# A change to a kernel

A Trainium2 kernel in raw Bass. Each change is traced through the code before it is run; then its result is given, and at the end why.

## The inputs

From the reference program:

~~~python
kernel_name = 'mk_adaln_d1_jaxref_r4_555c22'
~~~

The reference program's inputs, by name, type and shape:

~~~text
L0_attn_x: float32 [4, 512, 512]
L0_attn_Wq: float32 [512, 2048]
L0_attn_bq: float32 [2048]
L0_attn_Wk: float32 [512, 2048]
L0_attn_bk: float32 [2048]
L0_attn_Wv: float32 [512, 2048]
L0_attn_bv: float32 [2048]
L0_attn_Wo: float32 [2048, 512]
L0_attn_bo: float32 [512]
L0_ffn_gate_weight: float32 [8, 512]
L0_ffn_w_gate: float32 [8, 352, 512]
L0_ffn_w_up: float32 [8, 352, 512]
L0_ffn_w_down: float32 [8, 512, 352]
L0_ffn_sw_gate: float32 [704, 512]
L0_ffn_sw_up: float32 [704, 512]
L0_ffn_sw_down: float32 [512, 704]
L0_c: float32 [4, 512]
L0_wmod: float32 [512, 3072]
~~~

## The kernel

This version passes the check below. Parts that the changes do not touch are left out, as marked.

~~~python
from contextlib import ExitStack
import numpy as np
import concourse.bass as bass
from concourse import mybir
F32 = mybir.dt.float32
F32R = mybir.dt.float32r
I32 = mybir.dt.int32
U32 = mybir.dt.uint32
ALU = mybir.AluOpType
ACT = mybir.ActivationFunctionType
AX_X = mybir.AxisListType.X
P = 128
D = 512
DC = D // P
B = 4
T = 512
TT = T // P
NT = B * TT
# ... lines 19 to 24 left out
E = 8
F = 352
FC = 3
# ... lines 28 to 30 left out
WE = 2 * DC * F + FC * D
NCH = 4 * NIT
CH = NX * WE // NCH
NSLOT = 2 * NT + E
NJ = 2 * NT + NSLOT
# ... lines 36 to 42 left out
S_PARTS = [(0, 1), (2,), (3,)]
# ... lines 44 to 48 left out
def coefficients():
    e, t, j = np.arange(E), np.arange(NT), np.arange(NSLOT)
    rows = {
# ... lines 52 to 63 left out
    flat = np.concatenate([np.asarray(rows[name], np.float32) for name, _ in COEFS])
    return np.ascontiguousarray(np.broadcast_to(flat, (P, COEF_W)))
def adaln_layer(nc, x, wq, bq, wk, bk, wv, bv, wo, bo, gate_t, wexp, c_t, wmod, ident_in, causal_in,
                tri_in, coef_in, out):
    ctx = ExitStack()
    with ctx:
        def sem(name):
            return ctx.enter_context(nc.semaphore(name))
        def sbuf(scope, name, shape, dt=F32):
            return scope.enter_context(nc.sbuf_tensor(name, shape, dt))
# ... lines 74 to 77 left out
        wx_hi_d = dram("experts_hi", (P, NX * WE))
        wx_lo_d = dram("experts_lo", (P, NX * WE))
        rows_d = dram("ffn_rows", (N + NSLOT * P, D))
        y_d = dram("slot_results", (NSLOT * P, D))
# ... lines 82 to 91 left out
        acc = sbuf(ctx, "acc", [P, NT, D])
# ... lines 93 to 100 left out
        acc_cols = acc[:, :, :].rearrange("p t d -> p (t d)")
        stage = [acc_cols[:, s * DC * D:(s + 1) * DC * D].rearrange("p (c n) -> p c n", c=DC) for s in range(3)]
        x_in = acc_cols[:, 3 * DC * D:4 * DC * D].rearrange("p (i n) -> p i n", i=TT)
        s12 = ExitStack()
# ... lines 105 to 109 left out
        s1 = ExitStack()
# ... lines 111 to 119 left out
        s1.close()
        s2 = ExitStack()
# ... lines 122 to 141 left out
        row_sum = sbuf(s2, "row_sum", [P, 2, TT])
        row_inv = sbuf(s2, "row_inv", [P, 2, TT])
        ch_raw = sbuf(s2, "ch_raw", [P, 2, CH])
        ch_hi = sbuf(s2, "ch_hi", [P, 2, CH], F32R)
        ch_lo = sbuf(s2, "ch_lo", [P, 2, CH], F32R)
# ... lines 147 to 154 stand in the diff
        gb_b = sbuf(s3, "gb_b", [P, B, D])
        xr = sbuf(s3, "xr", [P, 2, D])
        h2 = sbuf(s3, "h2", [P, 2, D])
        xin = sbuf(s3, "xin", [P, 2, D])
        xt_hi = sbuf(s3, "xt_hi", [P, 2, DC, P], F32R)
# ... lines 160 to 162 left out
        ht_hi = sbuf(s3, "ht_hi", [P, FC, P], F32R)
        ht_lo = sbuf(s3, "ht_lo", [P, FC, P], F32R)
        y_sb = sbuf(s3, "y_sb", [P, 2, D])
        bo_b = sbuf(s3, "bo_b", [P, D])
        g_raw = sbuf(s3, "g_raw", [P, DC, E])
# ... lines 168 to 173 stand in the diff
        sc = sbuf(s3, "sc", [P, NT, E])
        ra = sbuf(s3, "ra", [P, NT, E])
        rb = sbuf(s3, "rb", [P, NT, E])
        oh1 = sbuf(s3, "oh1", [P, NT, E])
        oh2 = sbuf(s3, "oh2", [P, NT, E])
# ... lines 179 to 185 left out
        top_w = sbuf(s3, "top_w", [P, 2, NT])
        pos_i = sbuf(s3, "pos_i", [P, 2, NT], U32)
        pos_r = sbuf(s3, "pos_r", [P, 2, NT], U32)
        j_le = sbuf(s3, "j_le", [P, NSLOT, E])
        j_eq = sbuf(s3, "j_eq", [P, NSLOT, E])
# ... lines 191 to 197 stand in the diff
            return a.rearrange(*dims[0:1], **dims[1]) if dims else a
        const_ld = sem("const_ld")
        stage_ld = [sem(f"stage_ld{s}") for s in range(3)]
        x_ld = sem("x_ld")
        silu_c = sem("silu_c")
# ... lines 203 to 264 left out
        c_chain = sem("c_chain")
        h2_scaled = sem("h2_scaled")
        g_hi_ok = sem("g_hi_ok")
        h2_ok = sem("h2_ok")
        h2_st = [sem("h2_st0"), sem("h2_st1")]
# ... lines 270 to 275 stand in the diff
        xt_ok = sem("xt_ok")
        gt_full = sem("gate_full")
        up_full = sem("up_full")
        silu_ok = sem("silu_ok")
        mid_ok = sem("mid_ok")
# ... lines 281 to 283 left out
        y_full = sem("y_full")
# ... lines 285 to 290 left out
        rt_sub = sem("rt_sub")
        rt_exp = sem("rt_exp")
        rt_hot = sem("rt_hot")
        rt_cnt = sem("rt_cnt")
        pos_ok = sem("pos_ok")
# ... lines 296 to 307 stand in the diff
            eng.wait_ge(const_ld, 6 * 16)
            for s, v in waits:
                eng.wait_ge(s, v)
        def walk_steps(eng, step):
            step(0, 0, True, False)
            with eng.Fori(0, HP - 1) as p:
# ... lines 314 to 324 left out
        out_t = out.rearrange("(t p) d -> p t d", p=P)
        rows_t = rows_d.rearrange("(t p) d -> p t d", p=P)
        y_t = y_d.rearrange("(t p) d -> p t d", p=P)
        q_v = q_d.rearrange("b j p t -> p b j t")
        loads = [("mod", 0), ("mod", 1)] + [("wq", g) for g in range(4)] + [("mod", m) for m in range(2, 6)]
        load_at = {what: i for i, what in enumerate(loads)}
# ... lines 331 to 338 left out
        def _(sp):
# ... lines 340 to 346 left out
            for i, (kind, m) in enumerate(loads[:-1]):
                if i >= 3:
                    was, k = loads[i - 3]
                    if was == "mod":
# ... lines 351 to 361 left out
            for a in range(0, NSLOT, 8):
                sp.dma_start(slots[:, a:a + 8, :],
                             zero[:, :].unsqueeze(1).to_broadcast([P, 8, D])).then_inc(zero_st, 16)
# ... lines 365 to 367 left out
            def q_rows(b, more):
                if more:
                    sp.wait_ge(tx_full, b * TT + TT)
                    sp.dma_start(x_in, x_t[:, bass.ds((b + 1) * TT, TT), :]).then_inc(x_ld, 16)
                for j in range(H):
                    sp.wait_ge(q_ev, b * H + (j + 1))
                    sp.dma_start(q_v[:, bass.ds(b, 1), j, :], q_out[:, j % 4, :].unsqueeze(1))\
# ... lines 375 to 380 left out
            with sp.Fori(0, B - 1) as b:
                q_rows(b, True)
            sp.wait_ge(mod_full, 3)
            i = len(loads) - 1
# ... lines 385 to 389 left out
            def load_q(p, b):
                sp.dma_start(q_raw[:, :, :], q_v[:, b, :, bass.ds(p * 64, 64)]).then_inc(q_ld, 16)
# ... lines 392 to 395 left out
            def step(p, b, first, last):
                n = p * B + b
                if not last:
                    sp.wait_ge(q_ok, n * 2 + 2)
                    load_q(p if b < B - 1 else p + 1, (b + 1) % B)
                if b == 1 and not (isinstance(p, int) and p == HP - 1):
                    nxt = (p + 1) * 2 * P
                    sp.wait_ge(wk_ok, p + 1)
                    sp.dma_start(wk_raw[:, :, :], wk_v[:, :, bass.ds(nxt, 2 * P)]).then_inc(wk_ld, 16)
                    sp.wait_ge(wv_ok, p + 1)
                    sp.dma_start(wv_raw[:, :, :], wv_v[:, :, bass.ds(nxt, 2 * P)]).then_inc(wv_ld, 16)
                    sp.wait_ge(wo_ok, p + 1)
                    sp.dma_start(wo_raw[:, :, :], wo_v[:, bass.ds((p + 1) * 2, 2), :]).then_inc(wo_ld, 16)
                for q in range(4):
                    c, s = n * 4 + q, q % 2
                    sp.wait_ge(ch_ok, c + 1)
                    sp.dma_start(wx_hi_d[:, bass.ds(c * CH, CH)], ch_hi[:, s, :].bitcast(F32)).then_inc(ch_st[s], 16)
                    sp.dma_start(wx_lo_d[:, bass.ds(c * CH, CH)], ch_lo[:, s, :].bitcast(F32)).then_inc(ch_st[s], 16)
                    if not (last and q >= 2):
                        sp.dma_start(ch_raw[:, s, :], wexp[:, bass.ds((c + 2) * CH, CH)]).then_inc(ch_ld[s], 16)
# ... lines 416 to 420 left out
            for i, dst in ((2, ga_b), (4, cb_b), (3, sb_b), (5, gb_b)):
# ... lines 422 to 428 left out
            def load_xr(t, s):
                sp.dma_start(xr[:, s, :].unsqueeze(1), x_t[:, bass.ds(t, 1), :]).then_inc(xr_ld[s], 16)
            def load_w(e, s):
                sp.dma_start(w_hi[:, s * WE:(s + 1) * WE].bitcast(F32), wx_hi_d[:, e * WE:(e + 1) * WE]).then_inc(w_ld[s], 16)
                sp.dma_start(w_lo[:, s * WE:(s + 1) * WE].bitcast(F32), wx_lo_d[:, e * WE:(e + 1) * WE]).then_inc(w_ld[s], 16)
            load_xr(0, 0)
            load_xr(1, 1)
            load_w(E, 0)
            load_w(E + 1, 1)
            def c_tile(t, i, more):
                s = i % 2
                sp.wait_ge(h2_ok, t + 1)
                sp.dma_start(rows_t[:, bass.ds(t, 1), :], h2[:, s, :].unsqueeze(1)).then_inc(h2_st[s], 16)
# ... lines 442 to 496 stand in the diff
                    for s in range(2):
                        with sp.If(load[s]):
                            sp.dma_start(w_hi[:, s * WE:(s + 1) * WE].bitcast(F32), wx_hi_d[:, bass.ds(nxt * WE, WE)])\
                              .then_inc(w_ld[s], 16)
                            sp.dma_start(w_lo[:, s * WE:(s + 1) * WE].bitcast(F32), wx_lo_d[:, bass.ds(nxt * WE, WE)])\
                              .then_inc(w_ld[s], 16)
                    if not (first and k == 0):
                        store_y(r - 1, (k + 1) % 2)
            def store_y(r, s):
                sp.wait_ge(y_ev, r + 1)
                sp.dma_start(y_t[:, bass.ds(r, 1), :], y_sb[:, s, :].unsqueeze(1)).then_inc(y_st[s], 16)
            routed(0, True, False)
            with sp.Fori(1, NSLOT // 2 - 1) as j:
                routed(j, False, False)
            routed(NSLOT // 2 - 1, False, True)
# ... lines 512 to 520 stand in the diff
        def _(pool):
            pool.memset(zero[:, :], 0.0).then_inc(zero_ok, 1)
            pool.memset(mh[:, :], -0.5).then_inc(mh_ok, 1)
            pool.wait_ge(mh_ok, 1)
            def seed(b):
                pool.wait_ge(ln_var, b + 1)
                pool.tensor_tensor(rs0[:, :], ve[:, :], mh[:, :], ALU.pow).then_inc(ln_seed, 1)
            seed(0)
            with pool.Fori(0, B - 1) as b:
                seed(b + 1)
            stage1_over(pool)
            pool.memset(acc[:, :, :], 0.0).then_inc(acc_ok, 1)
# ... lines 533 to 535 left out
            def run(what, base):
                for k, (raw, hi, lo, waits, done) in enumerate(what):
# ... lines 538 to 543 left out
            def base_of(p, b):
                done = 4 + sum(SPB[:b])
                if isinstance(p, int) and p == HP - 1 and b == B - 1:
# ... lines 547 to 553 left out
            def step(p, b, first, last):
# ... lines 555 to 557 left out
                for h in range(2):
                    if not last:
# ... lines 560 to 562 left out
                for q in range(4):
                    c, s = n * 4 + q, q % 2
                    waits = [(ch_ld[s], n * 32 + (q // 2 + 1) * 16)]
                    if not (first and q < 2):
# ... lines 567 to 569 left out
                at_end = isinstance(p, int) and p == HP - 1
                if b == 0:
                    waits = [(wo_ld, p * 16 + 16)]
                    if not first:
# ... lines 574 to 589 left out
            def c_tile(b, i, t):
                s = i % 2
                pool.wait_ge(c_var, t + 1)
                pool.tensor_tensor(rs0[:, s:s + 1], ve[:, s:s + 1], mh[:, s:s + 1], ALU.pow).then_inc(c_seed, 1)
                wait_apart(pool, (c_xn, t + 1))
                pool.tensor_tensor(h2[:, s, :].unsqueeze(1), h2[:, s, :].unsqueeze(1), cb_b[:, bass.ds(b, 1), :], ALU.mult)\
                    .then_inc(h2_scaled, 1)
                wait_apart(pool, (h2_scaled, t + 1))
                pool.tensor_tensor(h2[:, s, :].unsqueeze(1), h2[:, s, :].unsqueeze(1), sb_b[:, bass.ds(b, 1), :], ALU.add)\
                    .then_inc(h2_ok, 1)
            def add_y(t, n, s):
                wait_apart(pool, (y_gb, n + 1))
                pool.tensor_tensor(acc[:, bass.ds(t, 1), :], acc[:, bass.ds(t, 1), :], y_sb[:, s, :].unsqueeze(1),
                                   ALU.add).then_inc(y_add, 1)
            for t in range(TT):
                c_tile(0, t, t)
            def quad0(b, hidden, first):
                for i in range(TT):
                    n = b * TT + i
                    if hidden:
                        c_tile(b + 1, i, n + TT)
                    if not (first and i == 0):
                        add_y(n - 1, n - 1, (i + 1) % 2)
            quad0(0, True, True)
            with pool.Fori(1, B - 1) as b:
                quad0(b, True, False)
            quad0(B - 1, False, False)
            def scatter(t, k, count):
                pool.wait_ge(sc_ld[k], count)
# ... lines 619 to 625 stand in the diff
                    n = NT + b * TT + i
                    add_y((n - 1) % NT, n - 1, (i + 1) % 2)
                    if b in (1, 2):
                        if b == 1 and i == 0:
                            pool.wait_ge(pos_ok, 1)
                            pool.wait_ge(zero_st, 16 * (NSLOT // 8))
# ... lines 632 to 656 stand in the diff
            act.activation(c_silu[:, :, :], c_in[:, :, :], ACT.Silu).then_inc(silu_c, 1)
            for g in range(4):
                i = load_at["wq", g]
                act.wait_ge(stage_ld[i % 3], 16 * (i // 3 + 1))
                act.activation(wq_hi[:, :, g * D:(g + 1) * D], stage[i % 3], ACT.Copy).then_inc(wq_hi_ok, 1)
                if g == 0:
                    for i in range(TT):
                        act.wait_ge(hf_ok, i + 1)
                        act.activation(h_hi[:, :, i * P:(i + 1) * P], h_full[:, i % 2], ACT.Copy)\
                           .then_inc(hhi_ok, 1)
            def q_rows(b, more, first):
                for j in range(H):
                    act.wait_ge(q_full, b * H + (j + 1))
                    if not (first and j < 4):
# ... lines 671 to 673 left out
                    if more and j >= 11 and j < 15:
                        i = j - 11
                        wait_apart(act, (hf_ok, b * TT + (TT + i + 1)))
                        act.activation(h_hi[:, :, bass.ds((b + 1) * T + i * P, P)], h_full[:, i % 2],
                                       ACT.Copy).then_inc(hhi_ok, 1)
            q_rows(0, True, True)
            with act.Fori(1, B - 1) as b:
# ... lines 681 to 683 left out
            def k_part(p, n, h):
                wait_apart(act, (k_full, n * 2 + (h + 1)))
                act.activation(k_hi[:, h, :], bank[h][:, :], ACT.Identity,
                               bias=bk_c[:, bass.ds(p * 2 + h, 1)]).then_inc(k_hi_ok, 1)
            k_part(0, 0, 0)
            k_part(0, 0, 1)
            def step(p, b, first, last):
                n = p * B + b
                def exps(i):
                    h, rows = i // 3, S_PARTS[i % 3]
                    if i % 3 == 0 and not first:
                        act.wait_ge(pt_full, n * 6 + (3 * h - 3))
                    act.wait_ge(s_neg, n * 6 + (i + 1))
                    for r in rows:
                        at = ROW_AT[r] - ROW_AT[rows[0]]
                        ins = act.activation(prob[:, h, ROW_AT[r]:ROW_AT[r] + (r + 1) * P],
                                             bank[2 + i % 2][:, at:at + (r + 1) * P], ACT.Exp,
                                             bias=neg_max[:, h, r:r + 1], scale=SCALE,
                                             accum_out=row_sum[:, h, r:r + 1])
                    ins.then_inc(s_exp, 1)
                def v_part(g):
                    if g == 0 and not first:
                        act.wait_ge(o_full, n * 2)
                    act.wait_ge(v_full, n * 2 + (g + 1))
                    act.activation(v_hi[:, 2 * g:2 * g + 2, :], bank[g][:, :].rearrange("p (i n) -> p i n", i=2),
                                   ACT.Copy).then_inc(v_hi_ok, 1)
                def pt_part(h, g):
                    if g == 0 and not (first and h == 0):
                        act.wait_ge(o_full, n * 2 + h)
                    act.wait_ge(pt_full, n * 6 + (3 * h + g + 1))
                    act.activation(pt_hi[:, PT_AT[g]:PT_AT[g] + PT_LEN[g]], bank[4 + g % 2][:, 0:PT_LEN[g]],
                                   ACT.Copy).then_inc(pt_hi_ok, 1)
                def o_part(h):
                    free = [(wo_full, n * TT)] if h == 0 and not first else []
                    wait_apart(act, *free, (o_full, n * 2 + (h + 1)))
                    act.activation(o_hi[:, h, :], bank[6 + h][:, :], ACT.Identity,
                                   bias=bv_c[:, bass.ds(p * 2 + h, 1)]).then_inc(o_hi_ok, 1)
# ... lines 721 to 728 left out
                if not last:
# ... lines 730 to 735 left out
                if not last:
                    k_part(pn, n + 1, 1)
            walk_steps(act, step)
            act.wait_ge(wo_add, NIT * TT)
            def xt_part(n, s):
# ... lines 741 to 747 stand in the diff
                    ht_part(n - 1)
                if nxt:
# ... lines 750 to 755 stand in the diff
                act.wait_ge(ht_full, m + 1)
                for f in range(FC):
                    ins = act.activation(ht_hi[0:FK[f], f, :], bank[3][0:FK[f], f * P:(f + 1) * P], ACT.Copy)
                ins.then_inc(ht_hi_ok, 1)
            def y_part(m, s):
                act.wait_ge(y_full, m + 1)
# ... lines 762 to 794 stand in the diff
            def mm3(dst, terms):
                k, last = 0, 3 * len(terms) - 1
                for sh, sl, mh_, ml in terms:
                    for a, m in ((sh, mh_), (sh, ml), (sl, mh_)):
                        ins = pe.matmul(dst, a, m, start=(k == 0), stop=(k == last))
# ... lines 800 to 820 left out
            def transposes(b, i):
                pe.wait_ge(xn_ok, b * TT + (i + 1))
                if not (isinstance(b, int) and b == 0 and i < 2):
# ... lines 824 to 830 left out
            def q_rows(b, more, first):
                cols = bass.ds(b * T, T)
                pe.wait_ge(hlo_ok, b * TT + TT)
                for j in range(H):
                    if first and j % 4 == 0:
                        pe.wait_ge(wq_ok, j // 4 + 1)
                    if not (first and j < 4):
# ... lines 838 to 846 left out
            with pe.Fori(1, B - 1) as b:
# ... lines 848 to 855 left out
            def keys(n, pair, b, h, chunks):
                if chunks[0] == 0:
                    pe.wait_ge(wk_ok, pair + 1)
                    if not (isinstance(n, int) and n == 0):
                        pe.wait_ge(v_ok, n * 2 + (h - 1))
                for c in chunks:
                    for k, (a, m) in enumerate(((wk_hi, h_hi), (wk_hi, h_lo), (wk_lo, h_hi))):
# ... lines 863 to 877 left out
            def step(p, b, first, last):
                n = p * B + b
                def scores(i):
                    h, rows = i // 3, S_PARTS[i % 3]
# ... lines 882 to 884 left out
                    if not (first and i < 2):
                        pe.wait_ge(s_exp, n * 6 + (i - 1))
                    for r in rows:
                        w = (r + 1) * P
                        at = ROW_AT[r] - ROW_AT[rows[0]]
                        dst = bank[2 + i % 2][:, at:at + w]
                        for k, (a, m) in enumerate(((q_hi, k_hi), (q_hi, k_lo), (q_lo, k_hi))):
# ... lines 892 to 894 left out
                def values(t):
# ... lines 896 to 900 left out
                    rows = slice((b * TT + t) * P, (b * TT + t + 1) * P)
# ... lines 902 to 971 left out
            def turn_rows(n, s, count):
                pe.wait_ge(xin_ld[s], count)
                if not (isinstance(n, int) and n == 0):
                    pe.wait_ge(xt_ok, n)
                for c in range(DC):
                    ins = pe.transpose(bank[2][:, c * P:(c + 1) * P], xin[:, s, c * P:(c + 1) * P], ident[:, :])
                ins.then_inc(xt_full, 1)
            def half(n, s, wofs, which):
                if which == 0:
                    pe.wait_ge(xt_ok, n + 1)
                if not (isinstance(n, int) and n == 0):
                    pe.wait_ge((silu_ok, mid_ok)[which], n)
                at = (WG, WU)[which]
                mm3(bank[which][:, 0:F],
                    [(xt_hi[:, s, c, :], xt_lo[:, s, c, :], w_hi[:, wcol(wofs, at + c * F, F)],
                      w_lo[:, wcol(wofs, at + c * F, F)]) for c in range(DC)])\
                    .then_inc((gt_full, up_full)[which], 1)
            def wcol(wofs, at, width):
                if isinstance(wofs, int):
                    return slice(wofs + at, wofs + at + width)
                return bass.ds(wofs + at, width)
            def logits(n, s):
                if not (isinstance(n, int) and n == 0):
# ... lines 995 to 998 left out
            def turn_mid(m, s):
                pe.wait_ge(mid_ok, m + 1)
                if not (isinstance(m, int) and m == 0):
# ... lines 1002 to 1006 left out
            def down(m, s, wofs, free):
# ... lines 1008 to 1010 left out
                mm3(bank[4 + s][:, :],
                    [(ht_hi[0:FK[f], f, :], ht_lo[0:FK[f], f, :], w_hi[0:FK[f], wcol(wofs, WD + f * D, D)],
                      w_lo[0:FK[f], wcol(wofs, WD + f * D, D)]) for f in range(FC)]).then_inc(y_full, 1)
            def job(n, s, wofs, prev_ofs, route=False, prev=True, nxt=True, free=None):
                half(n, s, wofs, 0)
                if prev:
                    turn_mid(n - 1, 1 - s)
                half(n, s, wofs, 1)
                if route:
                    logits(n, s)
                if nxt:
                    turn_rows(n + 1, 1 - s, xcount(n + 1, 1 - s))
                if prev:
                    down(n - 1, 1 - s, prev_ofs, free)
# ... lines 1025 to 1028 left out
            pe.wait_ge(w_ld[0], 32)
            job(0, 0, 0, 0, route=True, prev=False)
            job(1, 1, 0, 0, route=True)
            job(2, 0, 0, 0, route=True)
            job(3, 1, 0, 0, route=True, free=(y_gb, 1))
            with pe.Fori(2, NT // 2) as j:
                for k in range(2):
                    job(j * 2 + k, k, 0, 0, route=True, free=(y_gb, j * 2 + (k - 2)))
            pe.wait_ge(w_ld[1], 32)
            job(NT, 0, WE, 0, free=(y_gb, NT - 2))
            job(NT + 1, 1, WE, WE, free=(y_gb, NT - 1))
# ... lines 1040 to 1045 left out
            with pe.Fori(NT // 2 + 1, NT) as j:
                for k in range(2):
                    job(j * 2 + k, k, WE, WE, free=(y_gb, j * 2 + (k - 2)))
            pe.wait_ge(tab_ok, 1)
            def read(row, r, most):
                return pe.value_load(tab[0:1, row, bass.ds(r, 1)], min_val=0, max_val=most)
            def routed(j, first, last):
# ... lines 1053 to 1072 stand in the diff
            with pe.Fori(2, NSLOT // 2 - 1) as j:
                routed(j, False, False)
            routed(NSLOT // 2 - 1, False, True)
            turn_mid(NJ - 1, 1)
            down(NJ - 1, 1, read(0, NSLOT - 1, 1) * WE, (y_ev, NSLOT - 2))
        @block.vector
        def _(dve):
# ... lines 1080 to 1087 left out
            def mod_piece(m):
# ... lines 1089 to 1093 left out
                if m in (1, 4):
                    dve.tensor_scalar(dst, src, 1.0, None, ALU.add).then_inc(mod_ev, 1)
                elif m in (0, 3):
                    dve.tensor_copy(dst, src).then_inc(mod_ev, 1)
                else:
                    link(dve.tensor_scalar(mod_a[:, :], src, -1.0, None, ALU.mult))
                    link(dve.tensor_tensor(mod_a[:, :], mod_a[:, :], src, ALU.max))
                    link(dve.tensor_scalar(mod_a[:, :], mod_a[:, :], 0.25, None, ALU.max))
                    link(dve.tensor_scalar(mod_s[:, :], src, 0.0, 2.0, ALU.is_ge, ALU.mult))
                    dve.scalar_tensor_tensor(out=dst, in0=mod_s[:, :], scalar=-1.0, in1=mod_a[:, :],
                                             op0=ALU.add, op1=ALU.mult).then_inc(mod_ev, 1)
            def norm_stats(b, base):
# ... lines 1106 to 1117 left out
                dve.tensor_scalar(ve[:, :], mv[:, :, 1], EPS, None, ALU.add).then_inc(ln_var, 1)
                dve.wait_ge(ln_seed, b + 1)
                chain(dve.tensor_tensor(nt1[:, :], rs0[:, :], rs0[:, :], ALU.mult))
                chain(dve.tensor_tensor(nt2[:, :], nt1[:, :], ve[:, :], ALU.mult))
                chain(dve.tensor_scalar(nt1[:, :], nt2[:, :], -0.5, 1.5, ALU.mult, ALU.add))
                chain(dve.tensor_tensor(rstd[:, :], nt1[:, :], rs0[:, :], ALU.mult))
                for i in range(TT):
                    dve.tensor_scalar(x_in[:, i, :], x_in[:, i, :], mv[:, i, 0:1], rstd[:, i:i + 1],
                                      ALU.subtract, ALU.mult).then_inc(xn_ok, 1)
            LN_CHAIN = 6
            def modulate(b, i, first):
                dve.wait_ge(tx_full, b * TT + (i + 1))
                if not (first and i < 2):
                    dve.wait_ge(hlo_ok, b * TT + (i - 1))
                for c in range(DC):
                    ins = dve.tensor_scalar(h_full[:, i % 2, c, :], bank[4 + i % 2][:, c * P:(c + 1) * P],
                                            modc[:, 1, c, bass.ds(b, 1)], modc[:, 0, c, bass.ds(b, 1)],
                                            ALU.mult, ALU.add)
                ins.then_inc(hf_ok, 1)
            def h_low(b, i):
                dve.wait_ge(hhi_ok, b * TT + (i + 1))
                cols = bass.ds(b * T + i * P, P)
# ... lines 1140 to 1161 left out
            def batch(b, first=False):
# ... lines 1163 to 1173 left out
            def low(dst, src, hi, bias, done):
                if bias is None:
                    dve.tensor_tensor(dst, src, hi.bitcast(F32), ALU.subtract).then_inc(done, 1)
                else:
                    dve.scalar_tensor_tensor(out=dst, in0=src, scalar=bias, in1=hi.bitcast(F32),
                                             op0=ALU.add, op1=ALU.subtract).then_inc(done, 1)
# ... lines 1180 to 1185 left out
            def step(p, b, first, last):
                n = p * B + b
                def maxima(i):
                    h, rows = i // 3, S_PARTS[i % 3]
# ... lines 1190 to 1197 left out
                    dve.tensor_scalar(neg_max[:, h, cols], row_max[:, h, cols], -SCALE, None,
                                      ALU.mult).then_inc(s_neg, 1)
                def normalise(i):
                    h, rows = i // 3, S_PARTS[i % 3]
# ... lines 1202 to 1220 left out
                def add(i):
# ... lines 1222 to 1253 left out
            def add_out(m, b, i):
                dve.wait_ge(wo_full, m * TT + (i + 1))
                t = b * TT + i
                dve.tensor_tensor(acc[:, t, :], acc[:, t, :], bank[i % 2][:, :], ALU.add).then_inc(wo_add, 1)
# ... lines 1258 to 1267 left out
            def c_tile(b, i, t):
                s = i % 2
                base = t * C_CHAIN
                k = [0]
                def chain(ins):
                    k[0] += 1
                    ins.then_inc(c_chain, 1)
                    wait_apart(dve, (c_chain, base + k[0]))
                a = acc[:, bass.ds(t, 1), :]
                chain(dve.tensor_tensor(a, a, bo_b[:, :].unsqueeze(1), ALU.add))
                chain(dve.tensor_tensor(a, a, ga_b[:, bass.ds(b, 1), :], ALU.mult))
                dve.wait_ge(xr_ld[s], (t - s) * 8 + 16)
                dve.tensor_tensor(a, a, xr[:, s, :].unsqueeze(1), ALU.add).then_inc(x1_ok, 1)
                wait_apart(dve, (x1_ok, t + 1))
                chain(dve.bn_stats(stat[:, s, :], acc[:, bass.ds(t, 1), :].rearrange("p a d -> p (a d)")))
                chain(dve.bn_aggr(mv[:, s, :], stat[:, s, :]))
                dve.tensor_scalar(ve[:, s:s + 1], mv[:, s, 1:2], EPS, None, ALU.add).then_inc(c_var, 1)
                dve.wait_ge(c_seed, t + 1)
                r = slice(s, s + 1)
                chain(dve.tensor_tensor(nt1[:, r], rs0[:, r], rs0[:, r], ALU.mult))
                chain(dve.tensor_tensor(nt2[:, r], nt1[:, r], ve[:, r], ALU.mult))
                chain(dve.tensor_scalar(nt1[:, r], nt2[:, r], -0.5, 1.5, ALU.mult, ALU.add))
                chain(dve.tensor_tensor(rstd[:, r], nt1[:, r], rs0[:, r], ALU.mult))
                if not (isinstance(t, int) and t < 2):
                    dve.wait_ge(h2_st[s], (t - s) * 8)
                dve.tensor_scalar(h2[:, s, :].unsqueeze(1), a, mv[:, s, 0:1], rstd[:, r],
                                  ALU.subtract, ALU.mult).then_inc(c_xn, 1)
# ... lines 1295 to 1303 left out
            def y_part(m, s, b):
                dve.wait_ge(y_full, m + 1)
                if not (isinstance(m, int) and m < 2):
                    dve.wait_ge(y_add, m - 1)
                dve.tensor_tensor(y_sb[:, s, :].unsqueeze(1), bank[4 + s][:, :].unsqueeze(1),
                                  gb_b[:, bass.ds(b, 1), :], ALU.mult).then_inc(y_gb, 1)
            def job(n, s, prev, nxt, b_prev=None, route=False):
                if prev:
                    ht_part(n - 1)
                dve.wait_ge(up_full, n + 1)
                dve.wait_ge(silu_ok, n + 1)
                if not (isinstance(n, int) and n < 2):
                    dve.wait_ge(ht_full, n - 1)
                dve.tensor_tensor(h_mid[:, s, :], gate_s[:, s, :], bank[1][:, 0:F], ALU.mult).then_inc(mid_ok, 1)
                if nxt:
                    xt_part(n + 1, 1 - s)
                if route:
                    dve.wait_ge(lg_full, n + 1)
                    dve.tensor_copy(lg[:, bass.ds(n, 1), :], bank[6][:, 0:E].unsqueeze(1)).then_inc(lg_ok, 1)
                if prev == "shared":
                    y_part(n - 1, 1 - s, b_prev)
            for t in range(TT):
                c_tile(0, t, t)
            xt_part(0, 0)
            def quad0(b, hidden, first):
                for i in range(TT):
                    n = b * TT + i
                    job(n, i % 2, None if first and i == 0 else "shared", True,
                        b_prev=b if i else b - 1, route=True)
                    if hidden:
                        c_tile(b + 1, i, n + TT)
            quad0(0, True, True)
            with dve.Fori(1, B - 1) as b:
                quad0(b, True, False)
            quad0(B - 1, False, False)
            def bt(a):
                return a.unsqueeze(2).to_broadcast([P, NT, E])
# ... lines 1341 to 1345 left out
            def first_of(scores_, top, hot_):
                link(dve.tensor_reduce(top, scores_, AX_X, ALU.max))
                link(dve.tensor_tensor(ra[:, :, :], scores_, bt(top), ALU.is_equal))
                link(dve.tensor_tensor(ra[:, :, :], ra[:, :, :], iota_e, ALU.mult))
                link(dve.tensor_reduce(r1[:, 1, :], ra[:, :, :], AX_X, ALU.min))
                link(dve.tensor_tensor(hot_, iota_e, bt(r1[:, 1, :]), ALU.is_equal))
            def route_b():
                dve.wait_ge(rt_exp, 1)
                link(dve.tensor_reduce(r1[:, 0, :], sc[:, :, :], AX_X, ALU.add))
                link(dve.reciprocal(r1[:, 2, :], r1[:, 0, :]))
                link(dve.tensor_tensor(sc[:, :, :], sc[:, :, :], bt(r1[:, 2, :]), ALU.mult))
                first_of(sc[:, :, :], r1[:, 3, :], oh1[:, :, :])
                link(dve.scalar_tensor_tensor(out=rb[:, :, :], in0=oh1[:, :, :], scalar=-4.0,
                                              in1=sc[:, :, :], op0=ALU.mult, op1=ALU.add))
                first_of(rb[:, :, :], r1[:, 4, :], oh2[:, :, :])
                dve.tensor_tensor(hot[:, :, :], oh1[:, :, :], oh2[:, :, :], ALU.add).then_inc(rt_hot, 1)
                link(dve.tensor_tensor(r1[:, 5, :], r1[:, 3, :], r1[:, 4, :], ALU.add))
                link(dve.tensor_scalar(r1[:, 5, :], r1[:, 5, :], 1e-20, None, ALU.add))
                link(dve.reciprocal(r1[:, 6, :], r1[:, 5, :]))
                for c in range(2):
                    link(dve.tensor_tensor(top_w[:, c, :], r1[:, 3 + c, :], r1[:, 6, :], ALU.mult))
            def route_c():
# ... lines 1368 to 1372 left out
                link(dve.tensor_tensor_scan(cum_et[:, :, :].rearrange(flat), cf("keep", NT * E),
                                            cnt_et[:, :, :].rearrange(flat), 0.0, ALU.mult, ALU.add))
# ... lines 1375 to 1377 left out
                link(dve.tensor_reduce(e1[:, 0, :], over[:, :, :], AX_X, ALU.add))
                link(dve.tensor_scalar(e1[:, 1, :], e1[:, 0, :], 1.0, None, ALU.max))
                link(dve.tensor_tensor_scan(e1[:, 2, :], cf("one_e", E), e1[:, 1, :], 0.0, ALU.mult, ALU.add))
                link(dve.tensor_tensor(e1[:, 3, :], e1[:, 2, :], e1[:, 1, :], ALU.subtract))
                link(dve.tensor_tensor(cum_et[:, :, :], cum_et[:, :, :], cnt_et[:, :, :], ALU.subtract))
                link(dve.scalar_tensor_tensor(
                    out=over[:, :, :], in0=e1[:, 3, :].unsqueeze(2).to_broadcast([P, E, NT]), scalar=float(P),
                    in1=cum_et[:, :, :], op0=ALU.mult, op1=ALU.add))
                link(dve.tensor_tensor(slot_base[:, :, :], before, over[:, :, :].rearrange("p e t -> p t e"),
                                       ALU.add))
                for c, hot_ in enumerate((oh1, oh2)):
                    link(dve.tensor_tensor(ra[:, :, :], slot_base[:, :, :], hot_[:, :, :], ALU.mult))
                    link(dve.tensor_reduce(r1[:, 7, :], ra[:, :, :], AX_X, ALU.add))
                    link(dve.tensor_copy(pos_i[:, c, :], r1[:, 7, :]))
                    ins = dve.tensor_scalar(pos_r[:, c, :], r1[:, 7, :], float(N), None, ALU.add)
                    link(ins)
                dve.tensor_copy(e1[:, 0, :], e1[:, 3, :]).then_inc(pos_ok, 1)
                tiles = cf("tiles", NSLOT * E, "p (j e) -> p j e", dict(e=E))
                first_ = e1[:, 3, :].unsqueeze(1).to_broadcast([P, NSLOT, E])
                link(dve.tensor_tensor(j_le[:, :, :], first_, tiles, ALU.is_le))
                link(dve.tensor_tensor(j_eq[:, :, :], first_, tiles, ALU.is_equal))
                for row, (src, name) in enumerate(((j_le, "parity"), (j_le, "even"), (j_le, "odd"),
                                                   (j_le, "next"), (j_eq, "load_0"), (j_eq, "load_1"))):
                    weight = cf(name, E).unsqueeze(1).to_broadcast([P, NSLOT, E])
                    link(dve.tensor_tensor(j_t[:, :, :], src[:, :, :], weight, ALU.mult))
                    link(dve.tensor_reduce(j_f[:, row, :], j_t[:, :, :], AX_X, ALU.add))
                dve.tensor_copy(tab[:, :, :], j_f[:, :, :]).then_inc(tab_ok, 1)
            job(NT, 0, "shared", True, b_prev=B - 1)
            route_a()
            job(NT + 1, 1, "shared", True, b_prev=0)
            route_b()
            job(NT + 2, 0, "shared", True, b_prev=0)
            route_c()
            job(NT + 3, 1, "shared", True, b_prev=0)
            with dve.Fori(1, B) as b:
                for i in range(TT):
                    job(b * TT + (NT + i), i % 2, "shared", True, b_prev=b if i else b - 1)
            job(2 * NT, 0, "shared", True, b_prev=B - 1)
            job(2 * NT + 1, 1, "routed", True)
            with dve.Fori(NT + 1, NJ // 2 - 1) as j:
                for k in range(2):
                    job(j * 2 + k, k, "routed", True)
            job(NJ - 2, 0, "routed", True)
# ... lines 1421 to 1432 stand in the diff
        if e < E:
            g, u, d = w_gate[e], w_up[e], w_down[e]
        else:
            part = slice((e - E) * F, (e - E + 1) * F)
            g, u, d = sw_gate[part], sw_up[part], sw_down[:, part]
        for at, w in ((WG, g), (WU, u)):
            out[:, e, at:at + DC * F] = w.T.reshape(DC, P, F).transpose(1, 0, 2).reshape(P, DC * F)
        rows = np.zeros((FC * P, D), d.dtype)
        rows[:F] = d.T
        out[:, e, WD:] = rows.reshape(FC, P, D).transpose(1, 0, 2).reshape(P, FC * D)
    return out.reshape(P, NX * WE)
# ... lines 1444 to 1470 left out
~~~

## The check

Each version is built for the chip and then run in the instruction-level simulator with its race detector on. The run must end, and the outputs must be finite and agree with the reference within bounds. A version can fail by a data race, a semaphore race, a deadlock, NaN or inf, wrong values, a read of memory that it has not written, or a refusal by the build. The simulator fills memory that was never written with NaN and refuses most reads of bytes that still belong to an earlier tile.

## Change 1, to the kernel above

~~~diff
--- before.py
+++ after.py
@@ -147,8 +147,6 @@
         s2.close()
         s12.close()
         s3 = ExitStack()
-        w_hi = sbuf(s3, "w_hi", [P, 2 * WE], F32R)
-        w_lo = sbuf(s3, "w_lo", [P, 2 * WE], F32R)
         ga_b = sbuf(s3, "ga_b", [P, B, D])
         cb_b = sbuf(s3, "cb_b", [P, B, D])
         sb_b = sbuf(s3, "sb_b", [P, B, D])
@@ -168,6 +166,7 @@
         g_hi = sbuf(s3, "g_hi", [P, DC, E], F32R)
         g_lo = sbuf(s3, "g_lo", [P, DC, E], F32R)
         tri = sbuf(s3, "tri", [P, P])
+        sign = sbuf(s3, "sign", [1, 1])
         ones = sbuf(s3, "ones", [P, P])
         coef = sbuf(s3, "coef", [P, COEF_W])
         lg = sbuf(s3, "lg", [P, NT, E])
@@ -191,7 +190,13 @@
         j_t = sbuf(s3, "j_t", [P, NSLOT, E])
         j_f = sbuf(s3, "j_f", [P, 6, NSLOT])
         tab = sbuf(s3, "tab", [P, 6, NSLOT], I32)
-        yg = sbuf(s3, "yg", [P, 2, 2, D])
+        yg = sbuf(s3, "yg", [P, 2, D])
+        s34 = ExitStack()
+        w_hi = sbuf(s34, "w_hi", [P, 2 * WE], F32R)
+        w_lo = sbuf(s34, "w_lo", [P, 2 * WE], F32R)
+        s34.close()
+        rows_0 = sbuf(s3, "rows_0", [P, NT, D])
+        rows_1 = sbuf(s3, "rows_1", [P, NT, D])
         s3.close()
         def cf(name, width, *dims):
             a = coef[:, COEF_AT[name]:COEF_AT[name] + width]
@@ -270,6 +275,7 @@
         g_ok = sem("g_ok")
         ones_ok = sem("ones_ok")
         w_ld = [sem("w_ld_even"), sem("w_ld_odd")]
+        w_ready = sem("w_ready")
         xin_ld = [sem("xin_ld0"), sem("xin_ld1")]
         xt_full = sem("xt_full")
         xt_hi_ok = sem("xt_hi_ok")
@@ -296,12 +302,12 @@
         tab_ok = sem("tab_ok")
         sc_ld = [sem("sc_ld0"), sem("sc_ld1")]
         sc_st = [sem("sc_st0"), sem("sc_st1")]
-        g_ld = [sem("g_ld0"), sem("g_ld1")]
+        g_ld = [sem(f"g_ld{s}") for s in range(4)]
         f_w1 = sem("f_w1")
         f_w2 = sem("f_w2")
         f_gb = sem("f_gb")
         f_ok = sem("f_ok")
-        out_st = [sem("out_st0"), sem("out_st1")]
+        out_st = sem("out_st")
         block = ctx.enter_context(nc.Block())
         def wait_apart(eng, *waits):
             waits = [(s, v if isinstance(v, int) else eng.to_reg(v)) for s, v in waits]
@@ -442,55 +448,20 @@
                 if more:
                     sp.wait_ge(x1_ok, t + 1)
                     load_xr(t + 2, s)
-            def load_xin(tile, m, s):
-                if not (isinstance(m, int) and m < 2):
-                    sp.wait_ge(xt_full, m - 1)
-                sp.dma_start(xin[:, s, :].unsqueeze(1), rows_t[:, bass.ds(tile, 1), :]).then_inc(xin_ld[s], 16)
-            for t in range(TT):
-                c_tile(t, t, True)
-            sp.wait_ge(h2_st[0], 16)
-            load_xin(0, 0, 0)
-            def quad0(b, hidden):
+            for b in range(B):
                 for i in range(TT):
-                    n = b * TT + i
-                    if hidden or i < TT - 1:
-                        sp.wait_ge(h2_st[(i + 1) % 2], b * 32 + 16 * ((i + 1) // 2 + 1))
-                    load_xin(n + 1 if (hidden or i < TT - 1) else 0, n + 1, (i + 1) % 2)
-                    if hidden:
-                        c_tile(n + TT, i, hidden == 1 or i < 2)
-            quad0(0, 1)
-            with sp.Fori(1, B - 2) as b:
-                quad0(b, 1)
-            quad0(B - 2, 2)
-            quad0(B - 1, 0)
-            def quad1(b, scatter, final):
-                for i in range(TT):
-                    n = b * TT + (NT + i)
-                    if final and i == TT - 1:
-                        for s in range(2):
-                            sp.wait_ge(sc_st[s], 16 * NT)
-                    load_xin(n + 1 - NT, n + 1, (i + 1) % 2)
-                    if isinstance(b, int) and b == 0 and i == 0:
-                        sp.wait_ge(y_full, NT)
-                        load_w(0, 0)
-                    if scatter:
-                        for k in range(2):
-                            t = (b - 1) * 2 * TT + (2 * i + k)
-                            if not (isinstance(b, int) and b == 1 and i == 0):
-                                sp.wait_ge(sc_st[k], (b - 1) * (TT * 32) + i * 32)
-                            sp.dma_start(yg[:, 0, k, :].unsqueeze(1), rows_t[:, bass.ds(t, 1), :])\
-                              .then_inc(sc_ld[k], 16)
-            quad1(0, False, False)
-            quad1(1, True, False)
-            quad1(2, True, False)
-            quad1(3, False, True)
+                    c_tile(b * TT + i, i, b < B - 1 or i < 2)
+            sp.wait_ge(y_full, NT)
+            load_w(0, 0)
+            for t in range(NT):
+                if t >= 2:
+                    sp.wait_ge(sc_st[t % 2], (t // 2) * 32)
+                sp.dma_start(yg[:, t % 2, :], rows_t[:, t, :]).then_inc(sc_ld[t % 2], 16)
             sp.wait_ge(tab_ok, 1)
             def routed(j, first, last):
                 for k in range(2):
                     r = j * 2 + k
                     n = r + 2 * NT
-                    if not (last and k == 1):
-                        load_xin(r + (NT + 1), n + 1, (k + 1) % 2)
                     nxt = sp.value_load(tab[0:1, 3, bass.ds(r, 1)], min_val=1, max_val=E)
                     load = [sp.value_load(tab[0:1, 4 + s, bass.ds(r, 1)], min_val=0, max_val=1) for s in range(2)]
                     wait_apart(sp, (y_full, n))
@@ -512,9 +483,9 @@
             store_y(NSLOT - 1, 1)
             for t in range(NT):
                 sp.wait_ge(f_ok, t + 1)
-                sp.dma_start(out_t[:, t, :], yg[:, 1, t % 2, :]).then_inc(out_st[t % 2], 16)
+                sp.dma_start(out_t[:, t, :], rows_1[:, t, :]).then_inc(out_st, 16)
+            sp.wait_ge(out_st, 16 * NT)
             for s in range(2):
-                sp.wait_ge(out_st[s], 16 * NT // 2)
                 sp.wait_ge(y_st[s], 16 * NSLOT // 2)
             sp.wait_ge(zero_st, 16 * (NSLOT // 8))
         @block.gpsimd
@@ -619,7 +590,7 @@
                 for c in range(2):
                     pool.indirect_dma_start(
                         out=rows_d, out_offset=bass.IndirectOffsetOnAxis(ap=pos_r[:, c, t:t + 1], axis=0),
-                        in_=yg[:, 0, k, :], in_offset=None,
+                        in_=yg[:, k, :], in_offset=None,
                         bounds_check=N + NSLOT * P - 1, oob_is_err=True).then_inc(sc_st[k], 16)
             for b in range(B):
                 for i in range(TT):
@@ -632,25 +603,26 @@
                         for k in range(2):
                             t = (b - 1) * 2 * TT + 2 * i + k
                             scatter(t, k, 16 * (t // 2 + 1))
+            pool.wait_ge(tab_ok, 1)
+            def weights_ready(r):
+                loads = [pool.value_load(tab[0:1, 1 + s, bass.ds(r, 1)], min_val=32, max_val=32 * E)
+                         for s in range(2)]
+                own = [] if isinstance(r, int) else [(w_ready, r)]
+                wait_apart(pool, (w_ld[0], loads[0]), (w_ld[1], loads[1]), *own)
+                pool.memset(sign[:, :], 1.0).then_inc(w_ready, 1)
+            weights_ready(0)
             add_y(NT - 1, 2 * NT - 1, 1)
+            with pool.Fori(1, NSLOT) as r:
+                weights_ready(r)
+            pool.wait_ge(y_full, NJ)
             for s in range(2):
                 pool.wait_ge(y_st[s], 16 * NSLOT // 2)
-            def gather(t):
-                s = t % 2
-                for c in range(2):
+            for t in range(NT):
+                for c, rows in enumerate((rows_0, rows_1)):
                     pool.indirect_dma_start(
-                        out=yg[:, c, s, :], out_offset=None, in_=y_d,
+                        out=rows[:, t, :], out_offset=None, in_=y_d,
                         in_offset=bass.IndirectOffsetOnAxis(ap=pos_i[:, c, t:t + 1], axis=0),
-                        bounds_check=NSLOT * P - 1, oob_is_err=True).then_inc(g_ld[s], 16)
-            gather(0)
-            gather(1)
-            for t in range(NT):
-                s = t % 2
-                pool.wait_ge(f_gb, t + 1)
-                pool.tensor_tensor(yg[:, 1, s, :], yg[:, 1, s, :], acc[:, t, :], ALU.add).then_inc(f_ok, 1)
-                if t + 2 < NT:
-                    pool.wait_ge(out_st[s], 16 * (t // 2 + 1))
-                    gather(t + 2)
+                        bounds_check=NSLOT * P - 1, oob_is_err=True).then_inc(g_ld[t % 4], 16)
         @block.scalar
         def _(act):
             act.wait_ge(const_ld, 6 * 16)
@@ -741,7 +713,12 @@
                 act.wait_ge(xt_full, n + 1)
                 act.activation(xt_hi[:, s], bank[2][:, :].rearrange("p (c n) -> p c n", c=DC), ACT.Copy)\
                    .then_inc(xt_hi_ok, 1)
-            def job(n, s, prev, nxt):
+            def load_xin(m, s, tile):
+                act.dma_start(xin[:, s, :].unsqueeze(1), rows_t[:, bass.ds(tile, 1), :]).then_inc(xin_ld[s], 16)
+            def load_hidden(m, s):
+                act.wait_ge(h2_st[s], (m - s) * 8 + 16)
+                load_xin(m, s, m)
+            def job(n, s, prev, nxt, load="again"):
                 act.wait_ge(gt_full, n + 1)
                 act.activation(gate_s[:, s, :], bank[0][:, 0:F], ACT.Silu).then_inc(silu_ok, 1)
                 if prev:
@@ -750,6 +727,10 @@
                     if not (isinstance(n, int) and n == 0):
                         act.wait_ge(up_full, n)
                     xt_part(n + 1, 1 - s)
+                if load == "first":
+                    load_hidden(n + 3, 1 - s)
+                elif load == "again":
+                    load_xin(n + 3, 1 - s, n + (3 - NT))
                 if prev == "routed":
                     y_part(n - 1, 1 - s)
             def ht_part(m):
@@ -762,33 +743,44 @@
                 if not (isinstance(m, int) and m < 2 * NT + 2):
                     act.wait_ge(y_st[s], (m - (2 * NT + s)) * 8)
                 act.activation(y_sb[:, s, :], bank[4 + s][:, :], ACT.Copy).then_inc(y_ev, 1)
+            load_hidden(0, 0)
+            load_hidden(1, 1)
             xt_part(0, 0)
-            job(0, 0, None, True)
-            job(1, 1, "shared", True)
-            with act.Fori(1, NT // 2) as j:
+            load_hidden(2, 0)
+            job(0, 0, None, True, "first")
+            job(1, 1, "shared", True, "first")
+            with act.Fori(1, NT // 2 - 2) as j:
                 for k in range(2):
-                    job(j * 2 + k, k, "shared", True)
-            job(NT, 0, "shared", True)
+                    job(j * 2 + k, k, "shared", True, "first")
+            job(NT - 4, 0, "shared", True, "first")
+            for n in range(NT - 3, NT + 1):
+                job(n, n % 2, "shared", True)
             act.wait_ge(rt_sub, 1)
             act.activation(sc[:, :, :], ra[:, :, :], ACT.Exp).then_inc(rt_exp, 1)
             job(NT + 1, 1, "shared", True)
-            with act.Fori(NT // 2 + 1, NT) as j:
+            with act.Fori(NT // 2 + 1, NT - 2) as j:
                 for k in range(2):
                     job(j * 2 + k, k, "shared", True)
+            job(2 * NT - 4, 0, "shared", True)
+            for s in range(2):
+                act.wait_ge(sc_st[s], 16 * NT)
+            for n in range(2 * NT - 3, 2 * NT):
+                job(n, n % 2, "shared", True)
             job(2 * NT, 0, "shared", True)
             act.wait_ge(y_add, 2 * NT)
             job(2 * NT + 1, 1, "routed", True)
-            with act.Fori(NT + 1, NJ // 2 - 1) as j:
+            with act.Fori(NT + 1, NJ // 2 - 2) as j:
                 for k in range(2):
                     job(j * 2 + k, k, "routed", True)
-            job(NJ - 2, 0, "routed", True)
-            job(NJ - 1, 1, "routed", False)
+            job(NJ - 4, 0, "routed", True)
+            job(NJ - 3, 1, "routed", True, None)
+            job(NJ - 2, 0, "routed", True, None)
+            job(NJ - 1, 1, "routed", False, None)
             ht_part(NJ - 1)
             y_part(NJ - 1, 1)
             for t in range(NT):
-                s = t % 2
-                act.wait_ge(g_ld[s], 32 * (t // 2 + 1))
-                act.activation(yg[:, 0, s, :], yg[:, 0, s, :], ACT.Copy, scale=top_w[:, 0, t:t + 1])\
+                act.wait_ge(g_ld[t % 4], 32 * (t // 4 + 1))
+                act.activation(rows_0[:, t, :], rows_0[:, t, :], ACT.Copy, scale=top_w[:, 0, t:t + 1])\
                    .then_inc(f_w1, 1)
         @block.tensor
         def _(pe):
@@ -1053,20 +1045,20 @@
                 for k in range(2):
                     r = j * 2 + k
                     n = r + 2 * NT
+                    if k == 1:
+                        was = par
                     par = read(0, r, 1)
-                    loads_0, loads_1 = read(1, r, 32 * E), read(2, r, 32 * E)
                     if first and k == 0:
                         free, prev_ofs = (y_gb, n - 2), WE
                     else:
-                        prev_ofs = read(0, r - 1, 1) * WE
+                        prev_ofs = (was if k == 1 else read(0, r - 1, 1)) * WE
                         if first:
                             free = (y_gb, 2 * NT - 1)
                         elif k == 0 and isinstance(j, int) and j == 1:
                             free = (y_gb, 2 * NT)
                         else:
                             free = (y_ev, r - 2)
-                    pe.wait_ge(w_ld[0], loads_0)
-                    pe.wait_ge(w_ld[1], loads_1)
+                    pe.wait_ge(w_ready, r + 1)
                     job(n, k, par * WE, prev_ofs, nxt=not (last and k == 1), free=free)
             routed(0, True, False)
             routed(1, False, False)
@@ -1421,12 +1413,14 @@
             job(NJ - 1, 1, "routed", False)
             ht_part(NJ - 1)
             for t in range(NT):
-                s = t % 2
+                a = rows_1[:, t, :]
                 dve.wait_ge(f_w1, t + 1)
-                dve.scalar_tensor_tensor(out=yg[:, 1, s, :], in0=yg[:, 1, s, :], scalar=top_w[:, 1, t:t + 1],
-                                         in1=yg[:, 0, s, :], op0=ALU.mult, op1=ALU.add).then_inc(f_w2, 1)
+                dve.scalar_tensor_tensor(out=a, in0=a, scalar=top_w[:, 1, t:t + 1],
+                                         in1=rows_0[:, t, :], op0=ALU.mult, op1=ALU.add).then_inc(f_w2, 1)
                 dve.wait_ge(f_w2, t + 1)
-                dve.tensor_tensor(yg[:, 1, s, :], yg[:, 1, s, :], gb_b[:, t // TT, :], ALU.mult).then_inc(f_gb, 1)
+                dve.tensor_tensor(a, a, gb_b[:, t // TT, :], ALU.mult).then_inc(f_gb, 1)
+                dve.wait_ge(f_gb, t + 1)
+                dve.tensor_tensor(a, a, acc[:, t, :], ALU.add).then_inc(f_ok, 1)
 def _experts(w_gate, w_up, w_down, sw_gate, sw_up, sw_down):
     out = np.zeros((P, NX, WE), w_gate.dtype)
     for e in range(NX):
~~~

### Trace

1. The diff in order.
- SBUF: w_hi/w_lo leave the head of s3. They reappear in s34 after `yg`, and s34 is closed, so `rows_0`/`rows_1` overlay them. `sign` [1,1] is new; `yg` is [P,2,D].
- Semaphores: new `w_ready`; `g_ld` becomes four; `out_st` becomes one.
- SP: xin loads removed; c_tile stores run straight through; yg loads become one loop; output stores come from rows_1.
- Pool: scatter reads `yg[:, k, :]`; `weights_ready` added; all gathers issued in one loop; final add removed.
- ACT: issues the xin loads three jobs ahead; waits on h2_st and sc_st; scales rows_0.
- PE: waits w_ready instead of w_ld; reuses `par` as `was`.
- DVE: final combine on rows_1, plus the acc add.

2. Space and overlay. WE = 2·4·352 + 3·512 = 4352. NSLOT = 40 and NJ = 72. w_hi and w_lo take 34816 B each, 69632 B together; rows_0 and rows_1 take 32768 B each, 65536 B. yg shrinks by 4096 B, so the peak does not grow. rows_0 lies on w_hi, and rows_1 lies on the end of w_hi and on w_lo. The s3 tensors shift, most of them onto s12 buffers. The waits that guard the first s3 writes (lines 416 to 420 and some Pool lines) are left out, so this part cannot be fully settled.

3. Do the gathers overwrite live weights? Pool executes `pool.wait_ge(y_full, NJ)`, which is 72 `down` groups complete, the last readers of w. Weight DMAs are covered by the w_ld waits in weights_ready(0..39), given that each load belongs to an expert with a slot (`e1[:, 1, :]` is at least 1). The coefficient rows are not printed. On the printed lines the overlay is ordered.

4. xin on ACT. Job n loads m = n+3 into slot 1-s. The earlier user of that slot is m = n+1, and `xt_part(n + 1, 1 - s)` has just waited xt_full >= n+2, so its transposes are done. The start loads 0 and 1, waits xt_full 1, then loads 2; job 0 loads 3. "first" covers n = 0, 1, 2..11 and 12, hence m up to 15. Jobs 13..16 load m = 16..19 from tiles 0..3. The middle loop gives n = 18..27, and job 28 loads m = 31 from tile 15. The sc_st waits then come before job 29 loads m = 32 from tile 16, the first routed slot. The last loop is n = 34..67, job 68 loads m = 71, and 69..71 load none. Every tile is loaded once per pass.

5. h2 rows. load_hidden waits (m-s)*8+16: 16 for m=0, 32 for m=2, 128 for m=15. Store t+2 of a slot follows DVE's own wait on store t, so no later increment can fill an earlier count. SP's yg loads have lost their direct h2_st wait. `sp.wait_ge(y_full, NT)` replaces it: down(15) needs xin tile 15, whose load waited for its store. The path is complete.

6. Can ACT stall the pipeline? load_hidden(n+3) needs c_tile(n+3), which DVE makes after its job n-1. That job needs only ACT's jobs up to n-1; for n=0 tile 3 is among the four made up front. The sc_st wait before job 29 needs Pool scatters through b=2, i=3 (n=27), after add_y(26), which needs y_gb 27 from DVE job 27. No cycle.

7. Scatter counts. Eight tiles per slot times two DMAs of 16 give 256 = 16*NT. SP reloads yg slot t%2 for t=2 at sc_st 32, both scatters of t=0. At most one pair is in flight per sc_st semaphore.

8. weights_ready. Pool raises w_ready to 1 after tab_ok and the w_ld waits, ahead of add_y(31). PE needs w_ready 1 for job 32, whose down(31) yields y_gb 32 for that add_y, so the order is right. A later load of one parity needs y_full from a job that itself needed w_ready, so counts stay ordered. The `min_val=32` bound depends on unprinted coefficients. For `sign`, each memset waits `(w_ready, r)` for the one before it.

9. Gathers. The removed code issued gather(0) and gather(1), then gather(t+2) only after `pool.wait_ge(out_st[s], 16 * (t // 2 + 1))`. That wait also implied that ACT had consumed g_ld[s] for t. The new loop is `for t in range(NT): for c, rows in ...: pool.indirect_dma_start(...).then_inc(g_ld[t % 4], 16)`, with no wait in it.
Does anything keep t=4 behind t=0? Four tiles share each semaphore: g_ld[0] carries t = 0, 4, 8, 12, eight DMAs of 16, total 128. ACT waits `g_ld[t % 4], 32 * (t // 4 + 1)`: 32 for t=0, 64 for t=4, 96 for t=8, 128 for t=12. Pool passes from t=0 to t=15 without waiting for ACT, so t=4 can be in flight when ACT tests 32.

10. Does one queue order them? The Trainium skill's DMA page says two DMAs in flight on one semaphore can let a wait pass before the earlier one has landed, because early engine completions of the later one fill the count. It asks for one semaphore per in-flight slot, and says sharing a queue is no substitute. So 32 on g_ld[0] can be made of t=0 c=0 plus t=4 c=0, with t=0 c=1 (rows_1) still missing. Only the 128 wait is exact. Four semaphores spread the problem but do not remove it.

11. The final chain. ACT scales rows_0, DVE combines into rows_1, and f_w2 and f_gb order its own writes. acc is complete through ACT's `y_add, 2 * NT` and f_w1. SP stores after f_ok; out_st is waited only at its total of 256, so that sharing is harmless. On PE, `was` at k=1 is slot r-1's parity, the right value.

12. Ranking. The overlay, xin prefetch, w_ready relay and scatter hold on printed lines. The certain structural fault is the g_ld sharing after the throttle's removal: ACT's wait at 32 can be met by other gathers' increments, and an unordered read of rows follows from it. The semaphore is met first. The forecast is a semaphore race on g_ld; the doubt is whether the detector treats gathers on one Pool queue as ordered.

Verdict before the run: it fails with a semaphore race (chance of passing: 27 in 100).

### Result

The version failed with a semaphore race.

~~~text
SemaphoreRace: Activation (I-3401) waits for semaphore $216 g_ld0 >= 32, which can be met by Pool (I-2117) (incremented it to 16), Pool (I-2120) (incremented it to 32) and also by Pool (I-2144) (incremented it to 64), Pool (I-2165) (incremented it to 80): on hardware the wait may pass after either.
~~~

## Trying a fix

Steps 9 and 10 found this fault: the message's g_ld0 >= 32 is ACT's wait for t=0, and the increments to 64 and 80 fit later tiles' gathers. Pool must hold gather t until ACT's f_w1 proves tile t-4's wait passed, without needing more semaphores.

~~~diff
--- before.py
+++ after.py
@@ -619,4 +619,6 @@
                 pool.wait_ge(y_st[s], 16 * NSLOT // 2)
             for t in range(NT):
+                if t >= 4:
+                    pool.wait_ge(f_w1, t - 3)
                 for c, rows in enumerate((rows_0, rows_1)):
                     pool.indirect_dma_start(
~~~

ACT raises f_w1 to t-3 only after its g_ld wait for tile t-4, so the pair for tile t increments after that wait. Each wait then counts exactly its own and earlier pairs: 32, 64, 96, 128. No cycle arises, since ACT needs only pairs already issued, and no space or semaphore is added. The remaining risk is a fault hidden behind this one, perhaps in the overlay on w_hi and w_lo or the final combine; it looks small. Chance of passing: 87 in 100.

The patched version passed the check.

The run confirms that holding Pool's gather t until `f_w1` reaches t-3 closes the race, though the patched version was not run on a chip. It cures the fault by real order and brings no second one to light. It gives up part of the change's run-ahead: a gather now waits until the tile four before it is scaled, though `rows_0` and `rows_1` have a place for each of the 16 tiles.

## Why change 1 failed

The deciding rule is on the Trainium skill's DMA page: early engine completions of a later DMA can fill an earlier one's count on a shared semaphore. Before the change, `pool.wait_ge(out_st[s], 16 * (t // 2 + 1))` let a semaphore be used again only after its tile was consumed and stored. The page reports stale reads on trn2, so on a chip a row could be scaled or combined before it landed.

The trace in hindsight. The forecast was right. Step 9 decided it, with no wait in the gather loop and four tiles on each semaphore, and step 10 gave the mechanism. Both hold, as do the recounted totals: 128 on each gather semaphore, tiles 3 to 15 loaded by jobs 0 to 12, and 256 on each `sc_st`. The result settles step 12's doubt: the increments of gathers on one Pool queue to one semaphore are not taken as ordered. Step 2 left open the waits that are not printed, and steps 3 and 8 leaned on unprinted coefficient rows. The patched version keeps the overlay, the `xin` prefetch and the `w_ready` relay, and the check passed with them.

To carry over. When a change removes the throttle between DMAs that share a semaphore, look, for each wait, at every increment that it does not count. Such an increment is safe when it is ordered after the wait, or after the increments that the wait counts. One that is ordered after neither can let the wait pass before the counted transfers have landed.
